# A change to a kernel

A Trainium2 kernel in raw Bass. Each change is traced through the code before it is run; then its result is given, and at the end why.

## The inputs

From the reference program:

~~~python
kernel_name = 'mk_perceiver_d1_seqx_r2_4fcb7f'
~~~

The reference program's inputs, by name, type and shape:

~~~text
x: float32 [1, 256, 512]
ctx_1024: float32 [1, 25088, 512]
mask_BxS2_if1: int32 [1, 25088]
L0_xattn_Wq: float32 [512, 512]
L0_xattn_Wk: float32 [512, 512]
L0_xattn_Wv: float32 [512, 512]
L0_xattn_Wo: float32 [512, 512]
L0_attn_gamma: float32 [512]
L0_attn_w_qkv: float32 [512, 3072]
L0_attn_w_out: float32 [1024, 512]
L0_ffn_w1: float32 [2048, 512]
L0_ffn_b1: float32 [2048]
L0_ffn_w2: float32 [512, 2048]
L0_ffn_b2: float32 [512]
~~~

## The kernel

This version passes the check below. Parts that the changes do not touch are left out, as marked.

~~~python
from contextlib import ExitStack
import concourse.bass as bass
from concourse import mybir
ALU = mybir.AluOpType
ACT = mybir.ActivationFunctionType
AX = mybir.AxisListType
F32 = mybir.dt.float32
F32R = mybir.dt.float32r
BF16 = mybir.dt.bfloat16
I32 = mybir.dt.int32
RADD = bass.bass_isa.ReduceOp.add
P = 128
S = 256
D = 512
TT = S // P
KD = D // P
HEADS = 16
DK = 32
DH = 64
INNER = HEADS * DH
KI = INNER // P
F = 2048
KF = F // P
GA = P // DK
GB = P // DH
NGA = HEADS // GA
NGB = HEADS // GB
LN_EPS = 1e-5
MAGIC = 1.5 * 2.0 ** 23
FAR = -2e9
NEAR = -1e9
BIG = 3e38
CHUNKS = ["wq", "wk", "wv", "wo", "a0", "a1", "a2", "a3", "q0", "k0", "v0", "q1", "k1", "v1",
          "b0", "b1", "b2", "b3", "o0", "o1"]
CH = {n: i for i, n in enumerate(CHUNKS)}
NRAW = 4
CUT = ["q0", "k0", "v0", "q1", "k1", "v1", "o0", "o1"]
TERNARY = ["a0", "a1", "a2", "a3", "b0", "b1", "b2", "b3"]
SLOT_OF = {"wq": 0, "wk": 1, "wv": 2, "wo": 3, "q0": 2, "k0": 0, "v0": 1, "q1": 3, "k1": 1, "v1": 2,
           "o0": 0, "o1": 3}
NSLOT = 4
LAG_T, LAG_PV = 2, 3
NPT = 5
NQK = 3
NQM = 3
PROJ = (["G0", "G1", "V0", "V1", "G2", "G3", "Y0", "Y1", "G4", "G5", "V2", "V3", "G6", "G7", "G8", "G9",
         "V4", "V5", "G10", "G11", "Y2", "Y3"] + [f"H{n}" for n in range(8)] + ["Z0", "Z1"])
MAG_A, MAG_B = 2, 5
ROUND_A, ROUND_B = {5: 0, 7: 1, 9: 2, 11: 3}, {8: 4, 10: 5, 12: 6, 14: 7}
TERN_A, TERN_B = 6, 9
TERN_LAG = 1
V_AT = (0, 7)
W_HI_A = {11: 2, 12: 2, 13: 2, 14: 2, 15: 2, 16: 2}
W_HI_B = {0: 4, 1: 4, 3: 4, 12: 2, 13: 2, 15: 2, 16: 2}
Y_A = {8: [0], 12: [1], 16: [2]}
Y_B = {14: [0, 1], 15: [2, 3], 17: [4, 5], 18: [6]}
def perceiver_layer(nc, x, ctx_in, mask, wq, wk, wv, wo, gamma, w_qkv, w_out, w1, b1, w2, b2, out):
    SK = ctx_in.shape[1]
    x_d = x.rearrange("b (t p) d -> p (b t) d", p=P)
    out_d = out.rearrange("b (t p) d -> p (b t) d", p=P)
    c_d = ctx_in[0, 0:S, :].rearrange("(t p) d -> p t d", p=P)
    gamma_d = gamma.rearrange("(k p) -> p k", p=P)
    def chunk_dram(i):
        n = CHUNKS[i]
        if n[0] == "w":
            return {"wq": wq, "wk": wk, "wv": wv, "wo": wo}[n].rearrange("(k p) n -> p k n", p=P)
        c = int(n[1])
        if n[0] in "qkv":
            at = "qkv".index(n[0]) * INNER + c * D
            return w_qkv.rearrange("(k p) n -> p k n", p=P)[:, :, at:at + D]
        if n[0] == "o":
            return w_out[c * D:(c + 1) * D, :].rearrange("(k p) n -> p k n", p=P)
        if n[0] == "a":
            return w1[c * D:(c + 1) * D, :].rearrange("(k p) n -> p k n", p=P)
        return w2[c * P:(c + 1) * P, :]
    es = ExitStack()
    with es:
        top = [-(-nc.sbuf_base // 64) * 64]
        WIDTH = {F32: 4, F32R: 4, BF16: 2, I32: 4}
        def place(name, shape, dt, at=None):
            size = WIDTH[dt]
            for n in shape[1:]:
                size *= n
            if at is None:
                at = top[0]
                top[0] += -(-size // 64) * 64
            return nc.alloc_sbuf_tensor_at(name, shape, dt, offset=at)
        xres = place("xres", [P, TT, D], F32)
        ctx_at = top[0]
# ... lines 90 to 92 left out
        hid = place("hid", [P, TT, F], F32, top[0])
        at = top[0] + 4 * TT * F
        b1_sb = place("b1_sb", [P, F], F32, at)
        hq = place("hq", [P, TT, F], BF16, at + 4 * F)
        hqT = place("hqT", [P, KF, S], BF16, at + 4 * F + 2 * TT * F)
        at += 4 * F + 2 * TT * F + 2 * KF * S
        xqT = place("xqT", [P, KD, S], BF16, at)
        xq = place("xq", [P, TT, D], BF16, at + 2 * KD * S)
        wsp = place("wsp", [P, NSLOT, 2, 4, D], F32R)
        w1T = place("w1T", [P, KD, F], BF16)
        w2T = place("w2T", [P, KF, D], BF16)
        nat = place("nat", [P, 2, 2 * D], BF16)
        xnT = place("xnT", [P, 2, KD, S], F32R)
        act_at = top[0]
        ctxT = place("ctxT", [P, 2, KD, S], F32R)
        oTA = place("oTA", [P, 2, KD, S], F32R)
        oTB = place("oTB", [P, 2, KI, S], F32R, act_at)
        v_at = top[0]
        vB = place("vB", [P, TT, INNER], F32)
        vA = place("vA", [P, TT, D], F32, v_at)
        prob_at = top[0]
        prob = place("prob", [P, 2, TT, S], F32)
# ... lines 115 to 130 left out
        b2_sb = place("b2_sb", [P, D], F32, ptr_at)
        own = place("own", [P, GA + GB], F32)
        gam = place("gam", [P, KD], F32)
        gam1 = place("gam1", [P, KD], F32)
# ... lines 135 to 145 left out
        def bank(name):
            return es.enter_context(nc.psum_tensor(name, [P, D], F32))
# ... lines 148 to 153 left out
        def sem(name):
            return es.enter_context(nc.semaphore(name))
# ... lines 156 to 180 left out
        BASE = 0
        ROOT = 1
        INV, SCALE, MS, GX, SX, DQ = 2, 3, 4, 5, 6, 7
        WSUM, WM, WS = 16, 18, 20
        HM, HG, HC, HDQ = 24, 26, 28, 30
        def col(c, n=1):
            return small[:, c:c + n]
        def proj(key):
            return proj_banks[PROJ.index(key) % 2]
        def proj_free(eng, key):
            at = PROJ.index(key)
            if at >= 2:
                kind, n = PROJ[at - 2][0], int(PROJ[at - 2][1:])
                done = {"V": (v_out, n + 1), "G": (qk_lo_ok, n + 1), "Y": (y_out, n + 1), "H": (y_out, 2 * TT + n + 1),
                        "Z": (y_out, 6 * TT + n + 1)}
                eng.wait_ge(*done[kind])
        def landed(eng, name):
            i = CH[name]
            eng.wait_ge(raw_in[i % NRAW], 16 * (i // NRAW + 1))
        def raw_of(name):
            return raw[:, CH[name] % NRAW]
        def slot(name):
            return wsp[:, SLOT_OF[name], 0], wsp[:, SLOT_OF[name], 1]
        def slot_free(eng, name):
            eng.wait_ge(*{"q0": (v_full, TT), "k0": (qk_full, NGA), "v0": (qk_full, NGA), "q1": (y_full, TT),
                          "k1": (v_full, 2 * TT), "v1": (qk_full, NGA + NGB // 2), "o0": (qk_full, NGA + NGB // 2),
                          "o1": (qk_full, NGA + NGB)}[name])
        def cut(eng, name):
            eng.wait_ge(w_lo_ok, 4 * (CUT.index(name) + 1))
        def tr_bank(n):
            return ((att, misc)[n % 2] if 12 <= n < 20 else (sc + pt)[n % 4])[:, :]
        def both(t):
            return t.rearrange("p a s -> p (a s)")
        block = es.enter_context(nc.Block())
        @block.sync
        def _(sp):
            def load(i):
                name = CHUNKS[i]
                if i >= NRAW:
# ... lines 220 to 222 left out
                    elif old in TERNARY:
                        sp.wait_ge(ternary, 2 * TERNARY.index(old) + 2)
                    else:
                        cut(sp, old)
                dst = raw_of(name)
                if name[0] == "b":
# ... lines 229 to 232 left out
            for i in range(len(CHUNKS)):
                load(i)
            sp.wait_ge(o_full, NGA + NGB)
            sp.wait_ge(qk_full, NGA + NGB)
            sp.dma_start(b2_sb[:, :], b2.rearrange("(a n) -> a n", a=1).to_broadcast([P, D])).then_inc(b2_in, 16)
            sp.wait_ge(y_full, 2 * TT)
# ... lines 239 to 244 left out
        def _(pool):
# ... lines 246 to 254 left out
            pool.tensor_copy(ident_b[:, :], ident[:, :]).then_inc(consts, 1)
            for n, (a, b, width) in enumerate(((0, GA, DK), (GA, GA + GB, DH))):
                m = own[:, a:b]
                pool.affine_select(out=m, in_=m, compare_op=ALU.is_ge, fill=0.0, base=0,
# ... lines 259 to 284 left out
            def power(c, e=0, n=1):
                asked[0] += 1
                pool.wait_ge(power_asked, asked[0])
                pool.tensor_tensor(col(c, n), col(c, n), power_of[:, e:e + n], ALU.pow).then_inc(power_ok, 1)
# ... lines 289 to 295 left out
            def lo_parts(n):
                for _ in range(n):
                    name, k = CUT[lo_done[0] // 4], lo_done[0] % 4
                    hi, lo = slot(name)
                    lo_done[0] += 1
                    pool.wait_ge(w_hi_ok, lo_done[0])
                    pool.tensor_tensor(lo[:, k], raw_of(name)[:, k], hi[:, k].bitcast(F32), ALU.subtract
                                       ).then_inc(w_lo_ok, 1)
            def queries(h):
                n, j = (h // GA, h % GA) if h < HEADS else (NGA + (h - HEADS) // GB, GA + h % GB)
                pool.wait_ge(qk_lo_ok, n + 1)
                if h >= NQM:
                    pool.wait_ge(s_full, h - NQM + 1)
                for a, part in enumerate((qk_hi, qk_lo)):
                    i = pool.tensor_scalar(qm[:, h % NQM, a], part[:, n % NQK, 0].bitcast(F32), own[:, j:j + 1], 1.0,
                                           ALU.mult, ALU.mult)
                i.then_inc(qm_ok, 1)
            def round_chunk(name):
                landed(pool, name)
                pool.wait_ge(wscale, TERNARY.index(name) // 4 + 1)
                r = both(raw_of(name))
                pool.tensor_scalar(r, r, col(WS + TERNARY.index(name) // 4), MAGIC, ALU.mult, ALU.add
                                   ).then_inc(rounded, 1)
            queries(0)
            queries(1)
            for i in range(HEADS + LAG_PV):
                if i + 2 < HEADS:
                    queries(i + 2)
                if i in ROUND_A:
                    round_chunk(TERNARY[ROUND_A[i]])
                lo_parts(W_HI_A.get(i, 0))
            for t in range(TT):
                power(8 * t + BASE, 0, 2)
            queries(HEADS)
            queries(HEADS + 1)
            for i in range(HEADS + LAG_PV):
                if i + 2 < HEADS:
                    queries(HEADS + i + 2)
                if i in ROUND_B:
                    round_chunk(TERNARY[ROUND_B[i]])
                lo_parts(W_HI_B.get(i, 0))
            for t in range(TT):
                power(8 * t + BASE)
# ... lines 339 to 342 left out
        def _(act):
            act.dma_start(xres[:, :, :], x_d).then_inc(x_in, 16)
            with nc.allow_non_contiguous_dma(reason="512 values, once"):
                act.dma_start(gam[:, :], gamma_d).then_inc(gamma_in, 16)
            def tr(n, dst):
                act.wait_ge(tr_full, n + 1)
                act.activation(dst, tr_bank(n), ACT.Copy).then_inc(tr_hi, 1)
            def weight_t(n, name):
                for k in range(4):
                    tr(4 + 4 * n + k, slot(name)[0][:, k])
            def values(n, dst):
                act.wait_ge(v_full, n + 1)
                act.activation(dst, proj(f"V{n}")[:, :], ACT.Copy).then_inc(v_out, 1)
            def qk(n):
                c = (DK if n < NGA else DH) ** -0.25
                act.wait_ge(qk_full, n + 1)
                if n >= NQK:
                    old = n - NQK
                    act.wait_ge(s_full, GA * (old + 1) if old < NGA else HEADS + GB * (old - NGA + 1))
                act.activation(both(qk_hi[:, n % NQK]), proj(f"G{n}")[:, :], ACT.Copy, scale=c).then_inc(qk_hi_ok, 1)
            def exp(h):
                act.wait_ge(max_ok, h + 1)
                if h >= 2:
                    act.wait_ge(pt_full, h - 1)
                for t in range(TT):
                    if h < HEADS:
                        n = P * (t + 1)
                        i = act.activation(prob[:, h % 2, t, 0:n], masked[:, h % 2, t, 0:n], ACT.Exp,
                                           bias=nmax[:, h, t:t + 1], scale=-1.0, accum_out=psums[:, h, t:t + 1])
                    else:
                        i = act.activation(prob[:, h % 2, t], sc[h % 2][:, S * t:S * t + S], ACT.Exp,
                                           bias=nmax[:, h, t:t + 1], accum_out=psums[:, h, t:t + 1])
                i.then_inc(exp_ok, 1)
            def copy_pt(h):
                act.wait_ge(pt_full, h + 1)
                if NPT <= h < HEADS:
                    act.wait_ge(o_full, (h - NPT) // GA + 1)
                elif h >= HEADS + NPT:
                    act.wait_ge(o_full, NGA + (h - HEADS - NPT) // GB + 1)
                n = 3 * P if h < HEADS else 4 * P
                act.activation(probT[:, h % NPT, 0:n], pt[h % 2][:, 0:n], ACT.Copy).then_inc(pt_out, 1)
            def o_hi(n):
                act.wait_ge(o_full, n + 1)
                dst = oTA[:, 0, n] if n < NGA else oTB[:, 0, n - NGA]
                act.activation(dst, att[:, 0:S], ACT.Copy).then_inc(o_hi_ok, 1)
            todo = [(name, k) for name in CUT for k in range(4)]
            def w_hi(n):
                for _ in range(n):
                    name, k = todo.pop(0)
                    if k == 0:
                        landed(act, name)
                        slot_free(act, name)
                    act.activation(slot(name)[0][:, k], raw_of(name)[:, k], ACT.Copy).then_inc(w_hi_ok, 1)
            def magnitudes(n):
                landed(act, TERNARY[n])
                if n % 4:
                    act.wait_ge(abs_ok, n)
                spare = both((w1T if n < 4 else w2T)[:, 0:4 * D // (F if n < 4 else D)])
                act.activation(spare, both(raw_of(TERNARY[n])), ACT.Abs, accum_out=asum[:, n:n + 1]
                               ).then_inc(abs_ok, 1)
            def tern(n):
                act.wait_ge(tern_t, n + 1)
                i, j = (n % 8) // 2, n % 2
                if n < 8:
                    dst = w1T[:, :, i * D + j * S:i * D + j * S + S]
                    src = misc_b.rearrange("p (k f) -> p k f", k=KD)
                else:
                    dst = w2T[:, 8 * j:8 * j + 8, i * P:(i + 1) * P]
                    src = misc_b.rearrange("p (k f) -> p k f", k=8)
                act.activation(dst, src, ACT.Copy).then_inc(tern_out, 1)
            for j in range(2):
                tr(j, both(ctxT[:, 0, 2 * j:2 * j + 2]))
            for j in range(2):
                tr(2 + j, both(xnT[:, 0, 2 * j:2 * j + 2]))
            weight_t(0, "wq")
            weight_t(1, "wk")
            qk(0)
            qk(1)
            for i in range(HEADS + LAG_PV):
                if i < HEADS:
                    exp(i)
                if i == 0:
                    weight_t(2, "wv")
                    for t in range(TT):
                        values(t, vA[:, t])
                if i == 1:
                    weight_t(3, "wo")
                if 0 <= i - TERN_A - TERN_LAG < 8:
                    tern(i - TERN_A - TERN_LAG)
                if i % GA == 1 and i // GA + 2 < NGA:
                    qk(i // GA + 2)
                if 0 <= i - LAG_T < HEADS:
                    copy_pt(i - LAG_T)
                if i >= LAG_PV and (i - LAG_PV) % GA == GA - 1:
                    o_hi((i - LAG_PV) // GA)
                if MAG_A <= i < MAG_A + 2:
                    magnitudes(2 * (i - MAG_A))
                    magnitudes(1 + 2 * (i - MAG_A))
                w_hi(W_HI_A.get(i, 0))
            for j in range(2):
                for k in range(2):
                    act.wait_ge(tr_full, 20 + j + 1)
                    act.wait_ge(gamma_ok, 1)
                    act.activation(xnT[:, 0, 2 * j + k], tr_bank(20 + j)[:, S * k:S * k + S], ACT.Copy,
                                   scale=gam1[:, 2 * j + k:2 * j + k + 1]).then_inc(tr_hi, 1)
            qk(NGA)
            qk(NGA + 1)
            for i in range(HEADS + LAG_PV):
                if i < HEADS:
                    exp(HEADS + i)
                if 0 <= i - TERN_B - TERN_LAG < 8:
                    tern(8 + i - TERN_B - TERN_LAG)
                if i == V_AT[0]:
                    values(2, vB[:, 0, 0:D])
                    values(3, vB[:, 1, 0:D])
                if i == V_AT[1]:
                    values(4, vB[:, 0, D:2 * D])
                    values(5, vB[:, 1, D:2 * D])
                if i % GB == 0 and i // GB + 2 < NGB:
                    qk(NGA + i // GB + 2)
                if 0 <= i - LAG_T < HEADS:
                    copy_pt(HEADS + i - LAG_T)
                if i >= LAG_PV and (i - LAG_PV) % GB == GB - 1:
                    o_hi(NGA + (i - LAG_PV) // GB)
                w_hi(W_HI_B.get(i, 0))
                if MAG_B <= i < MAG_B + 2:
                    magnitudes(4 + 2 * (i - MAG_B))
                    magnitudes(5 + 2 * (i - MAG_B))
            def xq_copy(t):
                act.wait_ge(xqt_full, t + 1)
                act.activation(xqT[:, :, P * t:P * t + P],
                               misc_b[:, 0:D].rearrange("p (k s) -> p k s", k=KD), ACT.Copy).then_inc(xqt_out, 1)
            xq_copy(0)
            for n in range(8):
                if n == 3:
                    xq_copy(1)
                t, f = n // 4, n % 4
                hs = hid[:, t, D * f:D * f + D]
                act.wait_ge(y_out, 2 * TT + n + 1)
                act.activation(hs, hs, ACT.Gelu).then_inc(gelu_ok, 1)
                act.wait_ge(gelu_ok, n + 1)
                if n:
                    act.wait_ge(sq_ok, n)
                act.activation(junk[:, :], hs, ACT.Square, accum_out=hsq[:, t, f:f + 1]).then_inc(sq_ok, 1)
            for n in range(2 * TT):
                act.wait_ge(hqt_full, n + 1)
                t, j = n // 2, n % 2
                act.activation(hqT[:, 8 * j:8 * j + 8, P * t:P * t + P], misc_b.rearrange("p (k s) -> p k s", k=8),
                               ACT.Copy).then_inc(hqt_out, 1)
        @block.tensor
        def _(pe):
            def tr4(n, tiles):
                if n >= 4 and n not in (12, 13):
                    pe.wait_ge(tr_lo, n - 1 if 14 <= n < 20 else n - 3)
                for j, t in enumerate(tiles):
                    i = pe.transpose(tr_bank(n)[:, P * j:P * j + P], t, ident[:, :])
                i.then_inc(tr_full, 1)
            def weight_t(n, name):
                landed(pe, name)
                for k in range(4):
                    tr4(4 + 4 * n + k, [raw_of(name)[:, o, P * k:P * k + P] for o in range(4)])
            def act_t(n, src):
                for j in range(2):
                    tr4(n + j, [src[:, t, P * (2 * j + k):P * (2 * j + k) + P] for k in range(2) for t in range(TT)])
            def product(dst, left, right, n):
                last = (n - 1, 2)
                for k in range(n):
                    for m, (a, b) in enumerate(((0, 0), (0, 1), (1, 0))):
                        i = pe.matmul(dst, left(a, k), right(b, k), start=(k, m) == (0, 0), stop=(k, m) == last)
                return i
            def values(n, aT, name):
                w = slot(name)
                t = n % 2
                proj_free(pe, f"V{n}")
                product(proj(f"V{n}")[:, :], lambda a, k: aT[:, a, k, P * t:P * t + P], lambda b, k: w[b][:, k], KD
                        ).then_inc(v_full, 1)
            def qk(n):
                if n < NGA:
                    q, k, m, kT = "wq", "wk", n, ctxT
                else:
                    p = n - NGA
                    q, k, m, kT = f"q{2 * p // NGB}", f"k{2 * p // NGB}", p % (NGB // 2), xnT
                    cut(pe, k)
                wq_, wk_ = slot(q), slot(k)
                proj_free(pe, f"G{n}")
                cols = slice(P * m, P * m + P)
                dst = proj(f"G{n}")
                product(dst[:, 0:S], lambda a, k: wq_[a][:, k, cols], lambda b, k: xnT[:, b, k], KD)
                product(dst[:, S:2 * S], lambda a, k: wk_[a][:, k, cols], lambda b, k: kT[:, b, k], KD
                        ).then_inc(qk_full, 1)
            def scores(h):
                if h >= 2:
                    pe.wait_ge(exp_ok, h - 1)
                pe.wait_ge(qm_ok, h + 1)
                n = h // GA if h < HEADS else NGA + (h - HEADS) // GB
                q = qm[:, h % NQM]
                k = (qk_hi[:, n % NQK, 1], qk_lo[:, n % NQK, 1])
                for t in range(TT):
                    width = P * (t + 1) if h < HEADS else S
                    for m, (a, b) in enumerate(((0, 0), (0, 1), (1, 0))):
                        i = pe.matmul(sc[h % 2][:, S * t:S * t + width], q[:, a, P * t:P * t + P], k[b][:, 0:width],
                                      start=m == 0, stop=m == 2)
                i.then_inc(s_full, 1)
            def prob_t(h):
                pe.wait_ge(prob_ok, h + 1)
                if h >= 2:
                    pe.wait_ge(pt_out, h - 1)
                at = 0
                for k in range(TT):
                    for t in range(k if h < HEADS else 0, TT):
                        i = pe.transpose(pt[h % 2][:, at:at + P], prob[:, h % 2, t, P * k:P * k + P], ident[:, :])
                        at += P
                i.then_inc(pt_full, 1)
            def attend(n):
                a = n < NGA
                g, per, width = (n, GA, DK) if a else (n - NGA, GB, DH)
                v = vA if a else vB
                pe.wait_ge(pt_out, (0 if a else HEADS) + per * (g + 1))
                if not a:
                    pe.wait_ge(v_out, 3 * TT if g >= NGB // 2 else 2 * TT)
                if n:
                    pe.wait_ge(o_lo_ok, n)
                for k in range(TT):
                    for j in range(per):
                        h = per * g + j
                        first = P if a and k else 0
                        i = pe.matmul(att[width * j:width * j + width, first:S],
                                      v[:, k, width * h:width * h + width],
                                      probT[:, (h if a else HEADS + h) % NPT, S * k:S * k + S - first],
                                      start=k == 0, stop=k == TT - 1, skip_group_check=True)
                i.then_inc(o_full, 1)
            def totals(m):
                pe.wait_ge(wsum_ok, m + 1)
                if m:
                    pe.wait_ge(tern_out, 8)
                pe.matmul(misc[:, 0:1], ones[:, :], col(WSUM + m), start=True, stop=True).then_inc(tot_full, 1)
            def tern(n):
                j = n % 2
                pe.wait_ge(ternary, n + 1)
                if n:
                    pe.wait_ge(tern_out, n)
                for m in range(8):
                    at = D * (m % 2) + P * (m // 2) if n < 8 else P * m
                    i = pe.transpose(misc_b[:, P * m:P * m + P], nat[:, j, at:at + P], ident_b[:, :])
                i.then_inc(tern_t, 1)
            def project(first, oT, chunks, k, m):
                pe.wait_ge(o_lo_ok, NGA * (first > 0) + k + 1)
                if first and k % 4 == 0:
                    cut(pe, chunks[k // 4])
                w = slot(chunks[k // 4])
                for t in range(TT):
                    dst = proj(f"Y{first + t}")
                    if k == 0:
                        proj_free(pe, f"Y{first + t}")
                    for n, (a, b) in enumerate(((0, 0), (0, 1), (1, 0))):
                        i = pe.matmul(dst[:, :], oT[:, a, k, P * t:P * t + P], w[b][:, k % 4],
                                      start=(k, n) == (0, 0), stop=(k, n) == (m - 1, 2), skip_group_check=True)
                    if k == m - 1:
                        i.then_inc(y_full, 1)
            pe.wait_ge(consts, 2)
            pe.wait_ge(ctx_ready, 1)
            act_t(0, ctx_sb)
            pe.wait_ge(normed, TT)
            act_t(2, norm)
            weight_t(0, "wq")
            weight_t(1, "wk")
            pe.wait_ge(tr_lo, 12)
            qk(0)
            qk(1)
            for i in range(HEADS + LAG_PV):
                if i < HEADS:
                    scores(i)
                if i == 0:
                    weight_t(2, "wv")
                    pe.wait_ge(tr_lo, 16)
                    for t in range(TT):
                        values(t, ctxT, "wv")
                if i == 1:
                    weight_t(3, "wo")
                if i == MAG_A + 3:
                    pe.wait_ge(tr_lo, 20)
                    totals(0)
                if 0 <= i - TERN_A - TERN_LAG < 8:
                    tern(i - TERN_A - TERN_LAG)
                if i % GA == 1 and i // GA + 2 < NGA:
                    qk(i // GA + 2)
                if 0 <= i - LAG_T < HEADS:
                    prob_t(i - LAG_T)
                if i >= LAG_PV and (i - LAG_PV) % GA == GA - 1:
                    attend((i - LAG_PV) // GA)
                for k in Y_A.get(i, []):
                    project(0, oTA, ["wo"], k, KD)
            project(0, oTA, ["wo"], KD - 1, KD)
            pe.wait_ge(normed, 2 * TT)
            act_t(20, norm)
            pe.wait_ge(tr_lo, 24)
            qk(NGA)
            qk(NGA + 1)
            for i in range(HEADS + LAG_PV):
                if i < HEADS:
                    scores(HEADS + i)
                if i == MAG_B + 3:
                    totals(1)
                if 0 <= i - TERN_B - TERN_LAG < 8:
                    tern(8 + i - TERN_B - TERN_LAG)
                for n in range(2):
                    if i == V_AT[n]:
                        cut(pe, f"v{n}")
                        values(2 + 2 * n, xnT, f"v{n}")
                        values(3 + 2 * n, xnT, f"v{n}")
                if i % GB == 0 and i // GB + 2 < NGB:
                    qk(NGA + i // GB + 2)
                if 0 <= i - LAG_T < HEADS:
                    prob_t(HEADS + i - LAG_T)
                if i >= LAG_PV and (i - LAG_PV) % GB == GB - 1:
                    attend(NGA + (i - LAG_PV) // GB)
                for k in Y_B.get(i, []):
                    project(TT, oTB, ["o0", "o1"], k, KI)
            project(TT, oTB, ["o0", "o1"], KI - 1, KI)
            for t in range(TT):
                pe.wait_ge(xq_ok, t + 1)
                if t == 0:
                    pe.wait_ge(tern_out, 16)
                else:
                    pe.wait_ge(xqt_out, t)
                for k in range(KD):
                    i = pe.transpose(misc_b[:, P * k:P * k + P], xq[:, t, P * k:P * k + P], ident_b[:, :])
                i.then_inc(xqt_full, 1)
                pe.wait_ge(xqt_out, t + 1)
                for f in range(4):
                    n = 4 * t + f
                    proj_free(pe, f"H{n}")
                    for k in range(KD):
                        i = pe.matmul(proj(f"H{n}")[:, :], xqT[:, k, P * t:P * t + P], w1T[:, k, D * f:D * f + D],
                                      start=k == 0, stop=k == KD - 1)
                    i.then_inc(y_full, 1)
            for n in range(2 * TT):
                t, j = n // 2, n % 2
                pe.wait_ge(hq_ok, n + 1)
                if n:
                    pe.wait_ge(hqt_out, n)
                for k in range(8):
                    at = P * (8 * j + k)
                    i = pe.transpose(misc_b[:, P * k:P * k + P], hq[:, t, at:at + P], ident_b[:, :])
                i.then_inc(hqt_full, 1)
                if j == 0:
                    proj_free(pe, f"Z{t}")
                pe.wait_ge(hqt_out, n + 1)
# ... lines 691 to 696 left out
        def _(dve):
            n_step, n_power = [0], [0]
            def link(i):
                i.then_inc(step, 1)
                n_step[0] += 1
                dve.wait_ge(step, n_step[0])
            def power(i):
                i.then_inc(power_asked, 1)
                n_power[0] += 1
            def power_back(later=0):
                dve.wait_ge(power_ok, n_power[0] - later)
            def moments(t):
                link(dve.bn_stats(stat[:, t], xres[:, t]))
                link(dve.bn_aggr(mv[:, t], stat[:, t]))
            def centred(t, scale):
                return dve.tensor_scalar(norm[:, t], xres[:, t], mv[:, t, 0:1], col(8 * t + scale),
                                         ALU.subtract, ALU.mult)
            def tr(n, hi, lo):
                dve.wait_ge(tr_hi, n + 1)
                dve.tensor_tensor(lo, tr_bank(n), hi.bitcast(F32), ALU.subtract).then_inc(tr_lo, 1)
            def weight_t(n, name):
                for k in range(4):
                    tr(4 + 4 * n + k, slot(name)[0][:, k], slot(name)[1][:, k])
            def qk(n):
                c = (DK if n < NGA else DH) ** -0.25
                dve.wait_ge(qk_hi_ok, n + 1)
                dve.scalar_tensor_tensor(out=both(qk_lo[:, n % NQK]), in0=proj(f"G{n}")[:, :], scalar=c,
                                         in1=both(qk_hi[:, n % NQK]).bitcast(F32), op0=ALU.mult, op1=ALU.subtract
                                         ).then_inc(qk_lo_ok, 1)
            def maxima(h):
                dve.wait_ge(s_full, h + 1)
                if h < HEADS:
                    if h >= 2:
                        dve.wait_ge(exp_ok, h - 1)
                    for t in range(TT):
                        n = P * (t + 1)
                        i = dve.tensor_tensor_reduce(masked[:, h % 2, t, 0:n], sc[h % 2][:, S * t:S * t + n],
                                                     bias[:, t, 0:n], -1.0, BIG, ALU.add, ALU.min,
                                                     nmax[:, h, t:t + 1])
                else:
                    i = dve.tensor_reduce(nmax[:, h], sc[h % 2][:, :].rearrange("p (t s) -> p t s", t=TT),
                                          AX.X, ALU.max, negate=True)
                i.then_inc(max_ok, 1)
            def normalise(h):
                dve.wait_ge(exp_ok, h + 1)
                link(dve.reciprocal(rinv[:, h], psums[:, h]))
                for t in range(TT):
                    n = P * (t + 1) if h < HEADS else S
                    r = prob[:, h % 2, t, 0:n]
                    i = dve.tensor_scalar(r, r, rinv[:, h, t:t + 1], None, ALU.mult)
                i.then_inc(prob_ok, 1)
            def o_lo(n):
                dve.wait_ge(o_hi_ok, n + 1)
                o, m = (oTA, n) if n < NGA else (oTB, n - NGA)
                dve.tensor_tensor(o[:, 1, m], att[:, 0:S], o[:, 0, m].bitcast(F32), ALU.subtract).then_inc(o_lo_ok, 1)
            def add_y(n):
                dve.wait_ge(y_full, n + 1)
                t = n % 2
                dve.tensor_tensor(xres[:, t], xres[:, t], proj(f"Y{n}")[:, :], ALU.add).then_inc(y_out, 1)
                dve.wait_ge(y_out, n + 1)
            def weight_sum(m):
                dve.wait_ge(abs_ok, 4 * m + 4)
                dve.tensor_reduce(col(WSUM + m), asum[:, 4 * m:4 * m + 4], AX.X, ALU.add).then_inc(wsum_ok, 1)
            def weight_scale(m):
                dve.wait_ge(tot_full, m + 1)
                link(dve.tensor_scalar(col(WM + m), misc[:, 0:1], 1.0 / (F * D), 1e-5, ALU.mult, ALU.max))
                dve.reciprocal(col(WS + m), col(WM + m)).then_inc(wscale, 1)
            def ternary_half(n):
                dve.wait_ge(rounded, n // 2 + 1)
                if n >= 2:
                    dve.wait_ge(tern_t, n - 1)
                dst = nat[:, n % 2]
                link(dve.tensor_scalar(dst, both(raw_of(TERNARY[n // 2])[:, 2 * (n % 2):2 * (n % 2) + 2]), MAGIC, 1.0,
                                       ALU.subtract, ALU.min))
                dve.tensor_scalar(dst, dst, -1.0, None, ALU.max).then_inc(ternary, 1)
            dve.wait_ge(x_in, 16)
            for t in range(TT):
                moments(t)
                power(dve.tensor_scalar(col(8 * t + BASE), mv[:, t, 1:2], LN_EPS, None, ALU.add))
            dve.wait_ge(mask_in, 16)
            link(dve.tensor_scalar(pad[:, :], mask_sb[:, :], 0.0, FAR, ALU.is_equal, ALU.mult))
            dve.tensor_scalar(pad[:, 0:1], pad[:, 0:1], NEAR / FAR, None, ALU.mult).then_inc(pad_ready, 1)
            power_back()
            for t in range(TT):
                centred(t, BASE).then_inc(normed, 1)
            for j in range(2):
                tr(j, both(ctxT[:, 0, 2 * j:2 * j + 2]), both(ctxT[:, 1, 2 * j:2 * j + 2]))
            for j in range(2):
                tr(2 + j, both(xnT[:, 0, 2 * j:2 * j + 2]), both(xnT[:, 1, 2 * j:2 * j + 2]))
            weight_t(0, "wq")
            weight_t(1, "wk")
            dve.wait_ge(gamma_in, 16)
            dve.tensor_scalar(gam1[:, :], gam[:, :], 1.0, None, ALU.add).then_inc(gamma_ok, 1)
            dve.wait_ge(bias_ready, TT)
            qk(0)
            qk(1)
            for i in range(HEADS + LAG_PV):
                if i < HEADS:
                    maxima(i)
                if i == 0:
                    weight_t(2, "wv")
                if i == 1:
                    weight_t(3, "wo")
                if i % GA == 1 and i // GA + 2 < NGA:
                    qk(i // GA + 2)
                if 1 <= i <= HEADS:
                    normalise(i - 1)
                if i >= LAG_PV and (i - LAG_PV) % GA == GA - 1:
                    o_lo((i - LAG_PV) // GA)
                if i == MAG_A + 2:
                    weight_sum(0)
                if i == MAG_A + 3:
                    weight_scale(0)
                if TERN_A <= i < TERN_A + 8:
                    ternary_half(i - TERN_A)
            for t in range(TT):
                add_y(t)
                moments(t)
                link(dve.tensor_scalar(col(8 * t + BASE), mv[:, t, 1:2], LN_EPS, None, ALU.add))
                power(dve.tensor_scalar(col(8 * t + ROOT), mv[:, t, 1:2], float(D), None, ALU.mult))
            for t in range(TT):
                c = 8 * t
                power_back(TT - 1 - t)
                link(dve.tensor_scalar(col(c + INV), col(c + ROOT), col(c + BASE), 1e-12, ALU.mult, ALU.max))
                link(dve.reciprocal(col(c + INV), col(c + INV)))
                link(dve.tensor_scalar(col(c + SCALE), col(c + INV), col(c + BASE), D ** 0.5, ALU.mult, ALU.mult))
                centred(t, SCALE).then_inc(normed, 1)
            for j in range(2):
                dve.wait_ge(tr_hi, 20 + 2 * j + 2)
                for k in range(2):
                    dve.scalar_tensor_tensor(out=xnT[:, 1, 2 * j + k], in0=tr_bank(20 + j)[:, S * k:S * k + S],
                                             scalar=gam1[:, 2 * j + k:2 * j + k + 1],
                                             in1=xnT[:, 0, 2 * j + k].bitcast(F32),
                                             op0=ALU.mult, op1=ALU.subtract).then_inc(tr_lo, 1)
            qk(NGA)
            qk(NGA + 1)
            for i in range(HEADS + LAG_PV):
                if i < HEADS:
                    maxima(HEADS + i)
                if 1 <= i <= HEADS:
                    normalise(HEADS + i - 1)
                if i % GB == 0 and i // GB + 2 < NGB:
                    qk(NGA + i // GB + 2)
                if i >= LAG_PV and (i - LAG_PV) % GB == GB - 1:
                    o_lo(NGA + (i - LAG_PV) // GB)
                if i == MAG_B + 2:
                    weight_sum(1)
                if i == MAG_B + 3:
                    weight_scale(1)
                if TERN_B <= i < TERN_B + 8:
                    ternary_half(8 + i - TERN_B)
            def quant_scales(r, g, c, dq, m):
                link(dve.tensor_scalar(g, g, r, 1e-5, ALU.mult, ALU.max))
                link(dve.reciprocal(c, g))
                link(dve.tensor_scalar(c, c, r, 127.0, ALU.mult, ALU.mult))
                link(dve.tensor_scalar(dq, g, col(WM + m), 1.0 / 127.0, ALU.mult, ALU.mult))
            def greatest(n):
                dve.wait_ge(gelu_ok, n + 1)
                link(dve.tensor_reduce(habs[:, n // 4, n % 4:n % 4 + 1], hid[:, n // 4, D * (n % 4):D * (n % 4) + D],
                                       AX.X, ALU.max, apply_absolute_value=True))
            def hidden(n):
                t, f = n // 4, n % 4
                dve.wait_ge(y_full, 2 * TT + n + 1)
                dve.scalar_tensor_tensor(out=hid[:, t, D * f:D * f + D], in0=proj(f"H{n}")[:, :],
                                         scalar=col(8 * t + DQ), in1=b1_sb[:, D * f:D * f + D],
                                         op0=ALU.mult, op1=ALU.add).then_inc(y_out, 1)
            def quantise_hidden(t):
                dve.wait_ge(sq_ok, 4 * t + 4)
                link(dve.tensor_reduce(col(HM + t), hsq[:, t], AX.X, ALU.add))
                power(dve.tensor_scalar(col(HM + t), col(HM + t), 1.0 / F, LN_EPS, ALU.mult, ALU.add))
                link(dve.tensor_reduce(col(HG + t), habs[:, t], AX.X, ALU.max))
                power_back()
                quant_scales(col(HM + t), col(HG + t), col(HC + t), col(HDQ + t), 1)
                for a in range(2):
                    n = slice(a * F // 2, (a + 1) * F // 2)
                    link(dve.tensor_scalar(hid[:, t, n], hid[:, t, n], col(HC + t), MAGIC, ALU.mult, ALU.add))
                    link(dve.tensor_scalar(hq[:, t, n], hid[:, t, n], MAGIC, 127.0, ALU.subtract, ALU.min))
                    dve.tensor_scalar(hq[:, t, n], hq[:, t, n], -128.0, None, ALU.max).then_inc(hq_ok, 1)
# ... lines 875 to 911 left out
_INS = ['x', 'ctx_1024', 'mask_BxS2_if1', 'L0_xattn_Wq', 'L0_xattn_Wk', 'L0_xattn_Wv', 'L0_xattn_Wo',
        'L0_attn_gamma', 'L0_attn_w_qkv', 'L0_attn_w_out', 'L0_ffn_w1', 'L0_ffn_b1', 'L0_ffn_w2', 'L0_ffn_b2']
_OUTS = [((1, 256, 512), 'float32')]
def kernel(**inputs):
# ... lines 916 to 921 left out
    for name in _INS:
        a = _np.ascontiguousarray(inputs[name])
        arrays[f"in_{name}_dram"] = a
        args.append(nc.dram_tensor(f"in_{name}_dram", a.shape, _mybir.dt.from_np(a.dtype), kind="ExternalInput").ap())
    for i, (shape, dtype) in enumerate(_OUTS):
        dt = _mybir.dt.from_np(_np.dtype(dtype))
        args.append(nc.dram_tensor(f"out_{i}_dram", shape, dt, kind="ExternalOutput").ap())
# ... lines 929 to 933 left out
~~~

## The check

Each version is built for the chip and then run in the instruction-level simulator with its race detector on. The run must end, and the outputs must be finite and agree with the reference within bounds. A version can fail by a data race, a semaphore race, a deadlock, NaN or inf, wrong values, a read of memory that it has not written, or a refusal by the build. The simulator fills memory that was never written with NaN and refuses most reads of bytes that still belong to an earlier tile.

## Change 1, to the kernel above

~~~diff
--- before.py
+++ after.py
@@ -45,12 +45,14 @@
 NQM = 3
 PROJ = (["G0", "G1", "V0", "V1", "G2", "G3", "Y0", "Y1", "G4", "G5", "V2", "V3", "G6", "G7", "G8", "G9",
          "V4", "V5", "G10", "G11", "Y2", "Y3"] + [f"H{n}" for n in range(8)] + ["Z0", "Z1"])
-MAG_A, MAG_B = 2, 5
-ROUND_A, ROUND_B = {5: 0, 7: 1, 9: 2, 11: 3}, {8: 4, 10: 5, 12: 6, 14: 7}
-TERN_A, TERN_B = 6, 9
+QK_AT = 1
+WV_AT, WO_AT = 0, 3
+MAG_A, MAG_B = 3, 5
+ROUND_A, ROUND_B = {6: 0, 8: 1, 10: 2, 12: 3}, {8: 4, 10: 5, 12: 6, 14: 7}
+TERN_A, TERN_B = 7, 9
 TERN_LAG = 1
 V_AT = (0, 7)
-W_HI_A = {11: 2, 12: 2, 13: 2, 14: 2, 15: 2, 16: 2}
+W_HI_A = {12: 2, 13: 2, 14: 2, 15: 2, 16: 2, 17: 2}
 W_HI_B = {0: 4, 1: 4, 3: 4, 12: 2, 13: 2, 15: 2, 16: 2}
 Y_A = {8: [0], 12: [1], 16: [2]}
 Y_B = {14: [0, 1], 15: [2, 3], 17: [4, 5], 18: [6]}
@@ -421,20 +423,18 @@
             for i in range(HEADS + LAG_PV):
                 if i < HEADS:
                     exp(i)
-                if i == 0:
-                    weight_t(2, "wv")
-                    for t in range(TT):
-                        values(t, vA[:, t])
-                if i == 1:
-                    weight_t(3, "wo")
-                if 0 <= i - TERN_A - TERN_LAG < 8:
-                    tern(i - TERN_A - TERN_LAG)
-                if i % GA == 1 and i // GA + 2 < NGA:
-                    qk(i // GA + 2)
                 if 0 <= i - LAG_T < HEADS:
                     copy_pt(i - LAG_T)
                 if i >= LAG_PV and (i - LAG_PV) % GA == GA - 1:
                     o_hi((i - LAG_PV) // GA)
+                if i % GA == QK_AT and i // GA + 2 < NGA:
+                    qk(i // GA + 2)
+                if i in (WV_AT, WO_AT):
+                    weight_t(2 + (i == WO_AT), "wo" if i == WO_AT else "wv")
+                if 0 < i - WV_AT <= TT:
+                    values(i - WV_AT - 1, vA[:, i - WV_AT - 1])
+                if 0 <= i - TERN_A - TERN_LAG < 8:
+                    tern(i - TERN_A - TERN_LAG)
                 if MAG_A <= i < MAG_A + 2:
                     magnitudes(2 * (i - MAG_A))
                     magnitudes(1 + 2 * (i - MAG_A))
@@ -450,20 +450,17 @@
             for i in range(HEADS + LAG_PV):
                 if i < HEADS:
                     exp(HEADS + i)
-                if 0 <= i - TERN_B - TERN_LAG < 8:
-                    tern(8 + i - TERN_B - TERN_LAG)
-                if i == V_AT[0]:
-                    values(2, vB[:, 0, 0:D])
-                    values(3, vB[:, 1, 0:D])
-                if i == V_AT[1]:
-                    values(4, vB[:, 0, D:2 * D])
-                    values(5, vB[:, 1, D:2 * D])
-                if i % GB == 0 and i // GB + 2 < NGB:
-                    qk(NGA + i // GB + 2)
                 if 0 <= i - LAG_T < HEADS:
                     copy_pt(HEADS + i - LAG_T)
                 if i >= LAG_PV and (i - LAG_PV) % GB == GB - 1:
                     o_hi(NGA + (i - LAG_PV) // GB)
+                if i % GB == 0 and i // GB + 2 < NGB:
+                    qk(NGA + i // GB + 2)
+                for n, at in enumerate(V_AT):
+                    if at <= i < at + TT:
+                        values(2 + 2 * n + i - at, vB[:, i - at, n * D:n * D + D])
+                if 0 <= i - TERN_B - TERN_LAG < 8:
+                    tern(8 + i - TERN_B - TERN_LAG)
                 w_hi(W_HI_B.get(i, 0))
                 if MAG_B <= i < MAG_B + 2:
                     magnitudes(4 + 2 * (i - MAG_B))
@@ -612,24 +609,22 @@
             for i in range(HEADS + LAG_PV):
                 if i < HEADS:
                     scores(i)
-                if i == 0:
-                    weight_t(2, "wv")
+                if 0 <= i - LAG_T < HEADS:
+                    prob_t(i - LAG_T)
+                if i >= LAG_PV and (i - LAG_PV) % GA == GA - 1:
+                    attend((i - LAG_PV) // GA)
+                if i % GA == QK_AT and i // GA + 2 < NGA:
+                    qk(i // GA + 2)
+                if i in (WV_AT, WO_AT):
+                    weight_t(2 + (i == WO_AT), "wo" if i == WO_AT else "wv")
+                if 0 < i - WV_AT <= TT:
                     pe.wait_ge(tr_lo, 16)
-                    for t in range(TT):
-                        values(t, ctxT, "wv")
-                if i == 1:
-                    weight_t(3, "wo")
+                    values(i - WV_AT - 1, ctxT, "wv")
                 if i == MAG_A + 3:
                     pe.wait_ge(tr_lo, 20)
                     totals(0)
                 if 0 <= i - TERN_A - TERN_LAG < 8:
                     tern(i - TERN_A - TERN_LAG)
-                if i % GA == 1 and i // GA + 2 < NGA:
-                    qk(i // GA + 2)
-                if 0 <= i - LAG_T < HEADS:
-                    prob_t(i - LAG_T)
-                if i >= LAG_PV and (i - LAG_PV) % GA == GA - 1:
-                    attend((i - LAG_PV) // GA)
                 for k in Y_A.get(i, []):
                     project(0, oTA, ["wo"], k, KD)
             project(0, oTA, ["wo"], KD - 1, KD)
@@ -641,21 +636,20 @@
             for i in range(HEADS + LAG_PV):
                 if i < HEADS:
                     scores(HEADS + i)
+                if 0 <= i - LAG_T < HEADS:
+                    prob_t(HEADS + i - LAG_T)
+                if i >= LAG_PV and (i - LAG_PV) % GB == GB - 1:
+                    attend(NGA + (i - LAG_PV) // GB)
+                if i % GB == 0 and i // GB + 2 < NGB:
+                    qk(NGA + i // GB + 2)
+                for n, at in enumerate(V_AT):
+                    if at <= i < at + TT:
+                        cut(pe, f"v{n}")
+                        values(2 + 2 * n + i - at, xnT, f"v{n}")
                 if i == MAG_B + 3:
                     totals(1)
                 if 0 <= i - TERN_B - TERN_LAG < 8:
                     tern(8 + i - TERN_B - TERN_LAG)
-                for n in range(2):
-                    if i == V_AT[n]:
-                        cut(pe, f"v{n}")
-                        values(2 + 2 * n, xnT, f"v{n}")
-                        values(3 + 2 * n, xnT, f"v{n}")
-                if i % GB == 0 and i // GB + 2 < NGB:
-                    qk(NGA + i // GB + 2)
-                if 0 <= i - LAG_T < HEADS:
-                    prob_t(HEADS + i - LAG_T)
-                if i >= LAG_PV and (i - LAG_PV) % GB == GB - 1:
-                    attend(NGA + (i - LAG_PV) // GB)
                 for k in Y_B.get(i, []):
                     project(TT, oTB, ["o0", "o1"], k, KI)
             project(TT, oTB, ["o0", "o1"], KI - 1, KI)
@@ -793,16 +787,14 @@
             for i in range(HEADS + LAG_PV):
                 if i < HEADS:
                     maxima(i)
-                if i == 0:
-                    weight_t(2, "wv")
-                if i == 1:
-                    weight_t(3, "wo")
-                if i % GA == 1 and i // GA + 2 < NGA:
-                    qk(i // GA + 2)
                 if 1 <= i <= HEADS:
                     normalise(i - 1)
                 if i >= LAG_PV and (i - LAG_PV) % GA == GA - 1:
                     o_lo((i - LAG_PV) // GA)
+                if i % GA == QK_AT and i // GA + 2 < NGA:
+                    qk(i // GA + 2)
+                if i in (WV_AT, WO_AT):
+                    weight_t(2 + (i == WO_AT), "wo" if i == WO_AT else "wv")
                 if i == MAG_A + 2:
                     weight_sum(0)
                 if i == MAG_A + 3:
@@ -835,10 +827,10 @@
                     maxima(HEADS + i)
                 if 1 <= i <= HEADS:
                     normalise(HEADS + i - 1)
+                if i >= LAG_PV and (i - LAG_PV) % GB == GB - 1:
+                    o_lo(NGA + (i - LAG_PV) // GB)
                 if i % GB == 0 and i // GB + 2 < NGB:
                     qk(NGA + i // GB + 2)
-                if i >= LAG_PV and (i - LAG_PV) % GB == GB - 1:
-                    o_lo(NGA + (i - LAG_PV) // GB)
                 if i == MAG_B + 2:
                     weight_sum(1)
                 if i == MAG_B + 3:
~~~

### Trace

**Step 1. The diff, hunk by hunk.**
- Constants: `QK_AT = 1`, `WV_AT, WO_AT = 0, 3`, new. `MAG_A` 2→3, `TERN_A` 6→7, and the keys of `ROUND_A` and `W_HI_A` move one trip later. `PROJ` appears only as context and is unaltered.
- ACT, first attention: `copy_pt` and `o_hi` move ahead of `qk`, `weight_t`, `values` and `tern`; "wo" moves from i=1 to i=3; `values` goes from two calls at i=0 to one at each of i=1 and i=2. Semaphores: `v_full`, `v_out`, `qk_full`, `qk_hi_ok`, `tr_hi`.
- ACT, second attention: `copy_pt`, `o_hi`, `qk` come first, then `values`, one per trip from each `V_AT`.
- PE, first attention: `prob_t`, `attend`, `qk`, `weight_t`, `values`, `totals`, `tern`. Banks: `pt`, `att`, `misc`, the two proj banks.
- PE, second attention: the same reordering, with `cut` before each `values`.
- DVE, both loops: `normalise` and `o_lo` precede `qk`; `weight_t` "wo" moves to i=3.

**Step 2. Constants.** `GA = 128 // 32 = 4`, `GB = 128 // 64 = 2`, `NGA = 4`, `NGB = 8`, `TT = 2`, `KD = 4`. Every new name is defined at module level before use. No buffer changes size, so space is unaffected.

**Step 3. Does "wo" at i=3 collide with `attend` in bank `att`?** Transposes 16 to 19 alternate `att` and `misc` through `tr_bank`. The old PE order passed `pe.wait_ge(tr_lo, 20)` at i=5, ahead of `attend(0)` at i=6. Now that wait sits at i = MAG_A+3 = 6, and `attend` is placed before it in that trip. The direct wait no longer covers `attend(0)`.

An indirect chain remains. `attend(0)` follows `prob_t(3)`, issued at i=5, which has `pe.wait_ge(prob_ok, h + 1)`, value 4. That fourth increment comes from `normalise(3)`, DVE trip 4, after `weight_t(3, "wo")` in DVE trip 3. The Trainium skill's PSUM page states that the VectorE queue is strict FIFO, while its VectorE page warns that pipeline flushing is not a visibility fence. Here the hazard is the DVE's read of `att` finishing before PE overwrites it, and `normalise(3)` starts with `link(dve.reciprocal(...))`, whose completion is waited for before the tensor_scalars that raise `prob_ok`. The reads of the earlier transposes are therefore drained. ACT's reads precede too: each DVE `tr` has `dve.wait_ge(tr_hi, n + 1)`. That bank conflict is closed by `prob_ok`.

**Step 4. `misc` at i=6.** `totals(0)` keeps `pe.wait_ge(tr_lo, 20)` in front of its matmul. `tern(0)` comes at i = 7+1 = 8 and waits for `ternary` 1. DVE gives that in `ternary_half(0)`, trip 7, after `weight_scale(0)`, trip 6, has read `misc[:, 0:1]` under `link`. Closed by `dve.wait_ge(step, ...)` followed by the `ternary` increment.

**Step 5. Proj banks, first attention, by hand.** The order of use that `proj_free` assumes is `PROJ`:

index 0 G0, 1 G1, 2 V0, 3 V1, 4 G2, 5 G3, 6 Y0, 7 Y1, 8 G4, 9 G5, 10 V2, 11 V3, 12 G6.

For an entry at index `at`, PE waits on the consumer of `PROJ[at - 2]`. So `qk(2)`, G2, index 4, waits for V0: `"V": (v_out, n + 1)`, that is `v_out >= 1`.

Before the loop, `qk(0)` and `qk(1)` have `at` 0 and 1, so no proj wait.

PE trip i=0: `scores(0)`; `0 % 4 == 1` is false, so no `qk`; `i in (0, 3)` is true, so `weight_t(2, "wv")`, transposes 12 to 15. `0 < 0 - 0` is false, so no `values`. The old code put both `values` calls in this trip.

PE trip i=1: `scores(1)`; `prob_t` needs i ≥ 2; `attend` needs i ≥ 3; then `1 % 4 == QK_AT` and `1 // 4 + 2 = 2 < 4`, so `qk(2)`. Its `proj_free(pe, "G2")` waits for `v_out >= 1`. Only later in this same trip does `0 < 1 - 0 <= 2` issue `values(0, ctxT, "wv")`.

**Step 6. Can `v_out` reach 1 without that later PE call?** The printed incrementer is ACT's `values(n, dst)`, which begins `act.wait_ge(v_full, n + 1)`. `v_full` is incremented by the last matmul of PE's `values`. PE issues its stream in program order and a semaphore wait stops that stream, so `values(0)` cannot pass `qk(2)`.

ACT also stands still: in its trip 1, after `exp(1)`, it calls `qk(2)`, which waits for `qk_full >= 3`; `qk(0)` and `qk(1)` supply two. ACT's `values(0)` follows that. The cycle is PE `qk(2)` → `v_out` 1 → ACT `values(0)`, behind ACT `qk(2)` → `qk_full` 3 → PE `qk(2)`. Even apart from ACT's order, `v_out` 1 needs `v_full` 1, which is behind PE's own wait.

The old code issued `values(0)` and `values(1)` in trip 0, ahead of G2, so the order matched `PROJ`.

**Step 7. Does an earlier trip fail first?** Trip 0 is checked on each engine. PE transposes 12 and 13 carry no wait and use fresh `att` and `misc`; 14 waits for `tr_lo` 13, 15 for 14. ACT trip 0: `exp(0)`, then four `tr` calls. DVE trip 0: `maxima(0)`, then four `tr` calls. All three proceed, with the same accesses as before. In trip 1 DVE does `maxima(1)`, `normalise(0)`, then `qk(2)`, where it waits for `qk_hi_ok` 3 and stops. Pool's `queries` end up waiting for `qk_lo_ok` or `s_full`. Nothing that runs before the stop overlaps in a new way.

**Step 8. Second attention, for completeness.** At i=0, `0 % GB == 0` and `0 + 2 < 8`, so `qk(6)`, G6, index 12, waits for the consumer of index 10, V2: `v_out >= 3`. `values(2)` now follows `qk(6)` in that trip. The same inversion would stop PE again, were it reached.

**Step 9. Left-out lines.** Unseen parts include pieces of the Pool and DVE streams and of `load`; the verdict rests on the printed order of PE and on `proj_free`, and the printed increment of `v_out` at V0 is ACT's alone.

**Step 10. Weighing.** The `att` reuse is ordered by `prob_ok`. The inverted proj order is met on every schedule in trip 1 of the first attention: PE waits for the evacuation of V0 before it has computed V0. The forecast is a deadlock, with PE, ACT, DVE and then Pool all waiting.

Verdict before the run: it deadlocks (chance of passing: 2 in 100).

### Result

The version deadlocked.

~~~text
DeadlockException: Deadlock detected!
simulate(): machine quiescent with 45 timeline(s) still parked — deadlock:
  core 0 I-1095: parked on SemWait { wait: SyncWait { sync_type: semaphore, id: 127, ant_name: Some("v_out"), wait_mode: sem_ge_imm, wait_value: Some(1), wait_reg: None }, receive_overhead_ns: 29 }
  core 0 I-1112: parked on DeviceAcqu
~~~

## Trying a fix

Steps 5 and 6 found it: the message's `v_out` wait for 1 is G2's in `proj_free`. The printed message is cut. `PROJ` must list the new issue order; reordering calls would undo the change. Step 8's G6 needs this too, as does G10, now between V4 and V5.

~~~diff
--- before.py
+++ after.py
@@ -44,6 +44,6 @@
 NQK = 3
 NQM = 3
-PROJ = (["G0", "G1", "V0", "V1", "G2", "G3", "Y0", "Y1", "G4", "G5", "V2", "V3", "G6", "G7", "G8", "G9",
-         "V4", "V5", "G10", "G11", "Y2", "Y3"] + [f"H{n}" for n in range(8)] + ["Z0", "Z1"])
+PROJ = (["G0", "G1", "G2", "V0", "V1", "G3", "Y0", "Y1", "G4", "G5", "G6", "V2", "V3", "G7", "G8", "G9",
+         "V4", "G10", "V5", "G11", "Y2", "Y3"] + [f"H{n}" for n in range(8)] + ["Z0", "Z1"])
 QK_AT = 1
 WV_AT, WO_AT = 0, 3
~~~

Every `proj_free` now waits for the consumer of a product issued earlier, and banks alternate in issue order. `Y0` and `Y1` keep separate banks, as do `Y2` and `Y3`. One new risk: `attend(0)` no longer follows a direct wait for `v_out` 2. It rests on ACT's in-order completion, through `pt_out` 4 of a later trip, as other last-instruction increments do. No further inversion appears in the printed streams, so a pass is likely. Chance of passing: 90 in 100.

The patched version passed the check.

The run confirms that `PROJ` in the new issue order cures the deadlock, with every move of the change kept; the patched version was not run on a chip. No run tested the G6 or G10 entries alone. By the printed code G6 needed its move and G10 did not: with G10 at index 18 in the old table, it waits for V4, issued one trip earlier, and V5 at index 17 waits for G9, so both banks stay in order. `PROJ` therefore need not match the issue order in full. "reordering calls would undo the change" is too broad: `QK_AT = 3` would put `qk(2)` after both first-half `values` calls and leave the other moves in place, though G6 in the second half would still need its own cure. V1 now waits for G2's evacuation instead of G1's.

## Why change 1 failed

The deciding rule is in the code: `proj_free` takes its wait from the entry two places earlier in `PROJ`, so the in-order PE stream must issue each product after the one two places earlier, that is, keep the table's order within each of the two banks. G2 before V0 breaks that. Before the change, `values(0)` and `values(1)` in trip 0 preceded G2, and V2 and V3 preceded G6. A chip would hang as well, since a semaphore wait stops that stream there too.

The trace in hindsight. The forecast was right, and steps 5 and 6 decided it. The failing run settles step 6; it stops before `attend(0)`, so it does not settle step 3, the reuse of `att` after `prob_ok`. The patched version ran past that point and passed, which agrees with step 3. Step 8's inversion was not reached in the failing run; the patched version reorders `PROJ` there, so it does not have it. Step 9 named left-out pieces of the Pool and DVE streams and of `load`; the forecast did not rest on them.

To carry over. When calls that share rotating banks are reordered in unrolled loops, list the new issue order and compare it with the table from which the waits are computed, here `PROJ`: each call must come after the one whose consumer it waits for.
